# A change to a kernel

A Trainium2 kernel in raw Bass. Each change is traced through the code before it is run; then its result is given, and at the end why.

## The inputs

From the reference program:

~~~python
kernel_name = 'mk_gnn_preln_d4_gnn_r8_937a58'
~~~

The reference program's inputs, by name, type and shape:

~~~text
x: float32 [6250, 128]
src: int32 [100000]
dst: int32 [100000]
edge_attr_3: float32 [100000, 3]
edge_attr_50: float32 [100000, 50]
edge_attr_64: float32 [100000, 64]
edge_weight: float32 [100000]
L0_gnn_W_lin: float32 [128, 128]
L0_gnn_b_lin: float32 [128]
L0_gnn_W_att: float32 [256, 4]
L0_gnn_b_att: float32 [4]
L1_gnn_Wdesc: float32 [128, 64]
L1_gnn_Wi: float32 [128, 128]
L1_gnn_bi: float32 [128]
L1_gnn_Wj: float32 [128, 128]
L1_gnn_bj: float32 [128]
L1_gnn_Wri1: float32 [3, 128, 128]
L1_gnn_bri1: float32 [3, 128]
L1_gnn_Wri2: float32 [3, 128, 128]
L1_gnn_bri2: float32 [3, 128]
L1_gnn_Wd: float32 [128, 128]
L1_gnn_bd: float32 [128]
L1_gnn_u: float32 [128]
L1_gnn_Wra1: float32 [2, 128, 128]
L1_gnn_bra1: float32 [2, 128]
L1_gnn_Wra2: float32 [2, 128, 128]
L1_gnn_bra2: float32 [2, 128]
L2_gnn_msg_w: float32 [256, 128]
L2_gnn_msg_b: float32 [128]
L2_gnn_msg_g: float32 [128]
L2_gnn_msg_beta: float32 [128]
L2_gnn_upd_w: float32 [256, 128]
L2_gnn_upd_b: float32 [128]
L2_gnn_upd_g: float32 [128]
L2_gnn_upd_beta: float32 [128]
L2_gnn_gate_w: float32 [128, 1]
L2_gnn_gate_b: float32 [1]
L3_gnn_mlp_w1: float32 [128, 50]
L3_gnn_mlp_b1: float32 [128]
L3_gnn_mlp_w2: float32 [128, 128]
L3_gnn_mlp_b2: float32 [128]
L3_gnn_lin1_w: float32 [128, 128]
L3_gnn_lin2_w: float32 [128, 128]
L3_gnn_lin2_b: float32 [128]
~~~

## The kernel

This version passes the check below. Parts that the changes do not touch are left out, as marked.

~~~python
from contextlib import ExitStack
import concourse.bass as bass
from concourse import mybir
ALU = mybir.AluOpType
ACT = mybir.ActivationFunctionType
F32 = mybir.dt.float32
BF16 = mybir.dt.bfloat16
I32 = mybir.dt.int32
AX = mybir.AxisListType.X
P = 128
N = 6250
E = 100000
NB = -(-N // P)
NP = NB * P
GT = 8
T = 784
EP = T * P
PAD_KEY = NP - 1
SLOTS = T + NB - 1
G = 4
STEPS = SLOTS // G
H = 128
HEADS = 4
A50, A64, A3 = 50, 64, 3
C64 = A50
CM = A50 + A64
NREC = CM + A3 + 1
W_DST, W_SRC, W_POS, W_SJ = NREC, NREC + 1, NREC + 2, NREC + 4
RING = 8
SPARE = 16
QUAD = 4
META = 8
# ... lines 33 to 38 left out
MATS = ["W_lin", "Wi", "Wj", "Wri1_0", "Wri1_1", "Wri1_2", "Wri2_0", "Wri2_1", "Wri2_2", "Wd", "Wra1_0", "Wra1_1",
        "Wra2_0", "Wra2_1", "msg_top", "msg_bottom", "upd_top", "upd_bottom", "lin1", "lin2", "mlp_w2", "mlp_w1",
        "Wdesc", "W_att"]
VECS = ["bi", "bri1_0", "bri1_1", "bri1_2", "bri2_0", "bri2_1", "bri2_2", "bd", "u", "bra1_0", "bra1_1", "bra2_0",
# ... lines 43 to 48 stand in the diff
        self.i, self.half, self.par, self.fourth, self.quad, self.ring = i, half, par, fourth, quad, ring
class Chain:
    def __init__(self, eng, sem):
        self.eng, self.sem = eng, sem
        self.done, self.loop, self.per = 0, None, 0
# ... lines 54 to 57 left out
    def wait(self, back=0):
        n = self.done - back
        if n <= 0:
            return
        self.eng.wait_ge(self.sem, n if self.loop is None else self.loop * self.per + n)
def run_steps(eng, chain, stages, n, unroll=2):
# ... lines 64 to 67 left out
    def one(r, k=None):
# ... lines 69 to 88 left out
        before = chain.done
        one(first + u)
        chain.per = chain.per + chain.done - before if u else chain.done - before
# ... lines 92 to 102 left out
def wait_step(eng, sem, st, back=0):
    v = st.i + (1 - back)
    if isinstance(v, int) and v <= 0:
        return
    eng.wait_ge(sem, v)
def take_waits(eng, tally):
    eng.sem_inc(tally, 1)
def wait_load(eng, sems, st, n):
    eng.wait_ge(sems[st.par], st.half * (16 * n) + 16 * n)
def wait_quad(eng, r, name, st, n):
    eng.wait_ge(r[f"{name}{st.quad}"], st.fourth * (16 * n) + 16 * n)
# ... lines 114 to 123 left out
def dram(kn, name, shape, dt=F32):
    return kn.nc.dram_tensor(name, shape, dt, kind="Internal").ap()
def phase(kn, name, build, psums=(), sbufs=(), sems=(), pairs=()):
# ... lines 127 to 150 left out
def setup(kn, ctx):
    nc = kn.nc
    def sb(name, shape, dt=F32):
        return ctx.enter_context(nc.sbuf_tensor(name, shape, dt))
    kn.X = sb("x_nodes", [P, NB, H])
    kn.ident = sb("ident", [P, P])
    kn.identb = sb("identb", [P, P], BF16)
    kn.ones = sb("ones", [P, P])
    kn.before = sb("before", [P, P])
    kn.beforeb = sb("beforeb", [P, P], BF16)
    kn.iota = sb("iota", [P, P])
    kn.iotab = sb("iotab", [P, P], BF16)
# ... lines 163 to 170 stand in the diff
    kn.local = sb("local", [P, 2, SLOTS])
    kn.tile_of = sb("tile_of", [P, SLOTS])
def node_buffers(kn, ctx):
    def sb(name, shape, dt=F32):
        return ctx.enter_context(kn.nc.sbuf_tensor(name, shape, dt))
    kn.place = sb("k_place", [P, SLOTS], I32)
    kn.src_of = sb("k_src_of", [P, SLOTS], I32)
    kn.dst_of = sb("k_dst_of", [P, SLOTS], I32)
    kn.wt = sb("k_wt", [P, SLOTS])
    kn.cut = sb("k_cut", [P, SLOTS])
    kn.W = sb("k_weights", [P, len(MATS), H])
    kn.V = sb("k_vectors", [P, len(VECS)])
    kn.R = sb("k_rows", [P, len(ROWS), H])
    kn.Hn = sb("h_nodes", [P, NB, H])
    kn.AC = sb("acc", [P, NB, H])
    kn.TB = sb("table", [P, NB, H])
    kn.MT = sb("spare", [P, NB, H])
def flat(kn, t):
    return t[:, :, :].rearrange("p b h -> p (b h)")
def constants(kn):
    ins = kn.ins
    def build(r):
        def gpsimd(e, ch):
# ... lines 194 to 196 left out
            ch(e.tensor_copy(kn.iota[:, :], r["ii"][:, :]))
            e.tensor_copy(kn.pcol[:, :], r["ip"][:, :]).then_inc(r["ready"], 1)
        def vector(e, ch):
# ... lines 200 to 205 stand in the diff
            ch(e.tensor_copy(kn.iotab[:, :], kn.iota[:, :]))
            ch(e.tensor_scalar(kn.ident[:, :], kn.iota[:, :], kn.pcol[:, 0:1], None, ALU.is_equal))
            ch(e.tensor_scalar(kn.before[:, :], kn.iota[:, :], kn.pcol[:, 0:1], None, ALU.is_gt))
# ... lines 209 to 212 left out
        def sync(e, ch):
            full = (N // P) * P
            e.dma_start(kn.X[:, 0:N // P, :], ins["x"][0:full, :].rearrange("(b p) h -> p b h", p=P)).then_inc(r["ld"], 16)
            e.dma_start(kn.X[0:N - full, N // P, :], ins["x"][full:N, :]).then_inc(r["ld"], 16)
            e.wait_ge(r["ld"], 32)
        def scalar(e, ch):
            pass
        return dict(gpsimd=gpsimd, vector=vector, sync=sync)
    def build0(r):
        def vector(e, ch):
            ch(e.memset(kn.X[:, NB - 1, :], 0.0))
            ch.wait()
        return dict(vector=vector)
    phase(kn, "clear", build0)
    phase(kn, "const", build, sbufs=[("ii", [P, P], I32), ("ip", [P, 1], I32)], sems=["ready", "ld"])
def split_keys(kn):
    kn.lo_rows = dram(kn, "lo_rows", (2, EP), BF16)
    kn.khi = kn.keys_ctx.enter_context(kn.nc.sbuf_tensor("khi", [P, 2, T], F32))
    kn.klo = kn.keys_ctx.enter_context(kn.nc.sbuf_tensor("klo", [P, 2, T], F32))
    kn.kin = kn.keys_ctx.enter_context(kn.nc.sbuf_tensor("kin", [P, 2, T], I32))
    kn.klob = kn.keys_ctx.enter_context(kn.nc.sbuf_tensor("klob", [P, 2, T], BF16))
    kn.khib = kn.keys_ctx.enter_context(kn.nc.sbuf_tensor("khib", [P, 2, T], BF16))
# ... lines 235 to 255 left out
        return dict(sync=sync, vector=vector)
    phase(kn, "keys", build, sbufs=[("lin", [P, 2, T], I32), ("linb", [P, 2, T], BF16), ("a", [P, 2, T], I32),
                                     ("b", [P, 2, T], I32), ("c", [P, 2, T], I32)], sems=["ld", "lo", "st"])
def one_hots(kn, e, r, st, what, at=None):
    at = st.par if at is None else at
    w = P if what == "lo" else NB
    src = kn.klob if what == "lo" else kn.khib
    tiles = src[:, :, bass.ds(st.i * GT, GT)]
    return e.tensor_tensor(r["oh" + what][:, at, :, :, :], tiles.unsqueeze(3).to_broadcast([P, 2, GT, w]),
                           kn.iotab[:, None, None, 0:w].to_broadcast([P, 2, GT, w]), ALU.is_equal)
# ... lines 266 to 269 left out
            def hot(st):
                wait_step(e, r["pe"], st, 2)
                one_hots(kn, e, r, st, "lo")
                one_hots(kn, e, r, st, "hi").then_inc(r["hot"], 1)
# ... lines 274 to 288 left out
        return dict(vector=vector, tensor=tensor)
# ... lines 290 to 305 left out
                        ins = e.matmul(r["tiles"][:, q, h, 0:half], kn.ones[:, :],
                                       r["lt"][:, q, c, h * half:(h + 1) * half], start=(c == 0), stop=(c == nt - 1))
# ... lines 308 to 349 left out
                    ch(e.tensor_copy(kn.slot_reg[64 * q:64 * q + 32, cols], r["tiles"][0:32, q, h, 0:half]))
# ... lines 351 to 353 left out
                ch(e.tensor_copy(kn.tile_of[:, h * half:(h + 1) * half], r["tiles"][:, 1, h, 0:half]))
# ... lines 355 to 359 left out
        return dict(tensor=tensor, gpsimd=gpsimd, vector=vector)
# ... lines 361 to 365 left out
               sems=["sums", "iota", "less", "counted"])
def sort(kn):
    n = T // GT
    rec_tiles = kn.ins["rec"].rearrange("(t p) c -> p t c", p=P)
    kn.sorted = dram(kn, "sorted_records", (EP, P))
# ... lines 371 to 383 left out
            ch(e.tensor_copy(r["before"][:, 1, :, :, GT], kn.start[:, :, :]))
# ... lines 385 to 391 left out
                e.tensor_scalar(r["ohT"][:, st.par, :, :], r["rows"][:, st.par, :, :], kn.pcol[:, 0:1], None,
                                ALU.is_equal).then_inc(r["hot"], 1)
# ... lines 394 to 405 left out
                ch(e.tensor_tensor_scan(r["before"][:, st.par, :, :, :].rearrange("p q k t -> p (q k t)"),
                                        r["keep"][:, :, :, :].rearrange("p q k t -> p (q k t)"),
                                        r["own"][:, st.par, :, :, :].rearrange("p q k t -> p (q k t)"),
                                        0.0, ALU.mult, ALU.add))
# ... lines 410 to 418 left out
                ch(e.tensor_copy(r["rec"][:, st.par, :, W_DST:W_SRC + 1].rearrange("p t q -> p q t"), tiles))
# ... lines 420 to 422 left out
                ch(e.tensor_copy(r["idx"][:, st.par, :], r["pos"][:, 0, :]))
                e.tensor_scalar(r["rec"][:, st.par, :, W_POS], r["pos"][:, 1, :], 0.0, None, ALU.add
                                ).then_inc(r["placed"], 1)
# ... lines 426 to 434 left out
            def load_records(st):
                wait_free(e, r["sent"], st, GT)
                e.dma_start(r["rec"][:, st.par, :, 0:NREC], rec_tiles[:, bass.ds(st.i * GT, GT), :]
                            ).then_inc(r["rec_ld"][st.par], 16)
# ... lines 439 to 484 left out
        return dict(sync=sync, vector=vector, scalar=scalar, tensor=tensor, gpsimd=gpsimd)
    phase(kn, "sort", build, psums=[("same", [P, 4, 4, P], F32), ("rank", [P, 2, GT, 64], F32), ("count", [P, 2, BANK], F32)],
               sbufs=[("rows", [P, 2, 2, GT * P], BF16), ("rec", [P, 2, GT, P], F32), ("ohlo", [P, 2, 2, GT, P], BF16),
# ... lines 488 to 491 left out
               sems=["cleared", "hot_part", "hot", "counted", "own_ok", "scanned", "same_done", "masked", "ranked", "placed"],
               pairs=["ld", "rec_ld", "sent"])
def slot_columns(kn):
# ... lines 495 to 498 left out
    def build(r):
        def sync(e, ch):
            for n, t in ((kn.W, kn.ins["mats"]), (kn.V, kn.ins["vecs"])):
                e.dma_start(n[tuple([slice(None)] * len(t.shape))], t).then_inc(r["wld"], 16)
            e.dma_start(kn.R[:, :, :].rearrange("p r h -> p (r h)"),
                        kn.ins["rows"].to_broadcast([P, len(ROWS) * H])).then_inc(r["wld"], 16)
            for c in range(T // chunk):
                e.dma_start(meta[:, c * chunk:(c + 1) * chunk, :], srt[:, c * chunk:(c + 1) * chunk, CM:CM + META]
# ... lines 507 to 512 stand in the diff
                tiles = slot_values(kn, e, kn.slot_regs["vector"], st, 0)
                for j in range(G):
                    ch(e.tensor_copy(r["m"][:, bass.ds((st.i * G + j) * META, META)],
# ... lines 516 to 518 left out
            e.wait_ge(r["other_half"], 1)
# ... lines 520 to 525 left out
            e.wait_ge(r["spare"], 1)
            ch(e.tensor_copy(dump[:, :], r["ispare"][:, :]))
            ch.wait()
            ch(e.scalar_tensor_tensor(a[:, :], kn.local[:, 0, :], 0.0, a[:, :], ALU.is_ge, ALU.mult))
            ch(e.tensor_tensor(b[:, :], m[:, :, 6], dump[:, :], ALU.subtract))
            ch.wait()
# ... lines 532 to 538 stand in the diff
        def scalar(e, ch):
            e.wait_ge(r["ld"], 16 * (T // chunk))
            def pick(st):
                tiles = slot_values(kn, e, kn.slot_regs["scalar"], st, 0, STEPS // 2)
                for j in range(G):
                    ch(e.activation(r["m"][:, bass.ds((st.i * G + j + SLOTS // 2) * META, META)],
                                    meta[:, bass.ds(tiles[j], 1), :].rearrange("p a c -> p (a c)"), ACT.Copy))
# ... lines 546 to 554 stand in the diff
    i = VECS.index(name)
    return kn.V[:, i:i + 1]
def row(kn, name):
    return kn.R[:, ROWS.index(name), :]
def block(kn, t, b):
    return flat(kn, t)[:, bass.ds(b * P, P)]
def layernorm(kn, name, src=None, dst=None, func=ACT.Relu):
    src, dst = src or kn.X, dst or kn.Hn
    def build(r):
        def vector(e, ch):
            def stats(st):
                ch(e.bn_stats(r["six"][:, bass.ds(st.i * 6, 6)], block(kn, src, st.i)))
# ... lines 567 to 571 left out
            mv = r["mv"][:, :].rearrange("p (b k) -> p b k", k=2)
            e.tensor_copy(r["var"][:, :], mv[:, :, 1]).then_inc(r["var_ok"], 1)
            e.wait_ge(r["std"], 1)
            ch(e.reciprocal(r["rstd"][:, :], r["var"][:, :]))
            ch.wait()
            e.scalar_tensor_tensor(r["shift"][:, :], mv[:, :, 0], -1.0, r["rstd"][:, :], ALU.mult, ALU.mult
                                   ).then_inc(r["scales"], 1)
        def scalar(e, ch):
# ... lines 580 to 582 left out
            def norm(st):
                ch(e.activation(block(kn, dst, st.i), block(kn, src, st.i), func,
                                bias=r["shift"][:, bass.ds(st.i, 1)], scale=r["rstd"][:, bass.ds(st.i, 1)]))
            run_steps(e, ch, [(norm, 0)], NB)
            ch.wait()
        return dict(vector=vector, scalar=scalar)
    phase(kn, name, build, sbufs=[("six", [P, 6 * NB], F32), ("mv", [P, 2 * NB], F32), ("var", [P, NB], F32),
                                   ("rstd", [P, NB], F32), ("shift", [P, NB], F32)],
               sems=["var_ok", "std", "scales"])
# ... lines 592 to 594 left out
            def turn(st):
                wait_step(e, r["fetched"], st)
                wait_step(e, r["hT_ok"], st, 2)
                e.transpose(r["pA"][:, st.par, 0:P], r["hb"][:, st.par, :], kn.ident[:, :]).then_inc(r["turned"], 1)
# ... lines 599 to 635 left out
                e.tensor_tensor(kn.sij[:, bass.ds(st.i * 2 * HEADS, 2 * HEADS)], r["pD"][:, st.par, 0:2 * HEADS],
                                row(kn, "b_att")[:, 0:2 * HEADS], ALU.add).then_inc(r["s_ok"], 1)
# ... lines 638 to 647 left out
            e.scalar_tensor_tensor(r["at"][:, :], r["none"][:, :], BIG, kn.start[:, 1, :], ALU.mult, ALU.add
                                   ).then_inc(r["rows_ok"], 1)
        def sync(e, ch):
            e.wait_ge(r["rows_ok"], 1)
            e.dma_start(kn.firsts.rearrange("(p c) k -> p (c k)", p=P), flat(kn, kn.MT)).then_inc(r["zeroed"], 16)
            e.wait_ge(r["zeroed"], 16)
# ... lines 654 to 660 left out
        return dict(tensor=tensor, scalar=scalar, vector=vector, sync=sync, gpsimd=gpsimd)
    kn.firsts = dram(kn, "firsts", (EP, 8))
# ... lines 663 to 668 left out
def hot_stage(kn, e, r, q, free, back=2, iota=None):
    iota = kn.iota if iota is None else iota
    def hot(st):
        wait_step(e, free, st, back)
        for j in range(G):
            ins = e.tensor_scalar(r["oh"][:, st.par, j, :], iota[:, :],
                                  kn.local[:, q, bass.ds(st.i * G + j, 1)], None, ALU.is_equal)
        ins.then_inc(r["hot"], 1)
# ... lines 677 to 684 left out
        e.activation(one_hot(st), one_hot(st), ACT.Relu, bias=kn.ones[:, 0:1], scale=-1.0).then_inc(r["hot"], 1)
    return hot
def turn_hot_stage(kn, e, r, banks=2, ident=None):
    ident = kn.ident if ident is None else ident
    def turn(st):
        wait_step(e, r["hot"], st)
        wait_step(e, r["ohT_ok"], st, banks)
        for j in range(G):
            ins = e.transpose(r["pT"][:, st.par % banks, j, :], r["oh"][:, st.par, j, :], ident[:, :])
        ins.then_inc(r["turned"], 1)
    return turn
def copy_hot_stage(kn, e, r, used, banks=2):
# ... lines 697 to 702 left out
def slot_values(kn, e, regs, st, which, first=0):
    e.load(regs, kn.slot_reg[which:which + 1, bass.ds(st.i * G + first * G, G)])
    return [e.snap(g, min_val=0, max_val=(T if which % 64 == 0 else NB) - 1) for g in regs]
# ... lines 706 to 714 left out
            ins = e.tensor_tensor(acc, acc, r["pR"][:, st.par, j, :], ALU.add)
# ... lines 716 to 879 left out
        def scalar(e, ch):
            e.wait_ge(r["diffs"], 1)
            ch(e.activation(d0, d0, ACT.Exp))
            ch(e.activation(d1, d1, ACT.Exp))
            e.activation(r["mm"][:, :], r["mm"][:, :], ACT.Exp).then_inc(r["exps"], 1)
# ... lines 885 to 935 left out
def idx_stage(kn, e, r, columns, sems, n=G):
    def idx(st):
        wait_free(e, r[sems], st, n)
        e.tensor_copy(r["idx"][:, st.par, :], columns[:, bass.ds(st.i * G, G)]).then_inc(r["idx_ok"], 1)
    return idx
# ... lines 941 to 970 left out
        def scalar(e, ch):
            def exp(st):
                wait_step(e, r["a_ok"], st)
                e.activation(r["a"][:, st.par, :, :], r["a"][:, st.par, :, :], ACT.Exp).then_inc(r["exp_ok"], 1)
            run_steps(e, ch, [(exp, 0)], STEPS)
# ... lines 976 to 1014 left out
        def sync(e, ch):
            for c in range(T // chunk):
                e.dma_start(m[:, c * chunk:(c + 1) * chunk, :], recs[:, c * chunk:(c + 1) * chunk, CM:CM + 6]
                            ).then_inc(r["ld"], 16)
            e.wait_ge(r["ld"], 16 * (T // chunk))
# ... lines 1020 to 1096 left out
        def scalar(e, ch):
            run_steps(e, ch, [(fetch_stage(kn, e, r, kn.Hn), 0)], NB)
        def tensor(e, ch):
            def turn(st):
                wait_step(e, r["fetched"], st)
                wait_step(e, r["copied"], st, 2)
                e.transpose(r["pA"][:, st.par, 0:P], r["hb"][:, st.par, :], kn.ident[:, :]).then_inc(r["turned"], 1)
            run_steps(e, ch, [(turn, 0)], NB)
# ... lines 1105 to 1116 left out
    def exp(st):
        wait(st)
        ch(e.activation(part(r, st), part(r, st), ACT.Exp))
    def log(st):
        e.activation(part(r, st), part(r, st), ACT.Ln, bias=kn.half1[:, 0:1], scale=0.5).then_inc(done, 1)
# ... lines 1122 to 1125 left out
    def minus_abs(st):
        e.scalar_tensor_tensor(part(r, st), sec(kn, src, st), -1.0, sec(kn, src, st), ALU.mult, ALU.min
                               ).then_inc(done, 1)
# ... lines 1129 to 1168 left out
        def scalar(e, ch):
            log_sections(kn, e, ch, r, lambda st: wait_step(e, r["n1"], st), r["log1"])
            if w1:
                log_sections(kn, e, ch, r, lambda st: wait_step(e, r["n2"], st), r["log2"])
        def tensor(e, ch):
            if w1:
                run_steps(e, ch, [(product_stage(kn, e, w1, kn.MT, r["ssp1"], r["n2"], r["p"], r["lin_ok"]), 0)], NSEC)
            run_steps(e, ch, [(product_stage(kn, e, w2, inner, r["ssp2" if w1 else "ssp1"], r["done"], r["q"],
                                             r["out_ok"]), 0)], NSEC)
# ... lines 1178 to 1188 left out
        def scalar(e, ch):
            log_sections(kn, e, ch, r, lambda st: wait_step(e, r["n1"], st), r["log1"])
            log_sections(kn, e, ch, r, lambda st: wait_step(e, r["n2"], st), r["log2"])
        def tensor(e, ch):
            run_steps(e, ch, [(product_stage(kn, e, "Wi", kn.MT, r["ssp1"], r["n2"], r["p"], r["lin_ok"]), 0)], NSEC)
# ... lines 1194 to 1198 left out
        def scalar(e, ch):
            run_steps(e, ch, [(fetch_stage(kn, e, r, kn.MT, used="lin_ok"), 0)], NB)
            e.wait_ge(r["n1"], NB)
            log_sections(kn, e, ch, r, lambda st: None, r["log1"])
# ... lines 1203 to 1239 left out
        def sync(e, ch):
            run_steps(e, ch, [(load_records(kn, e, r, C64, A64, r["rec_turned"]), 0)], STEPS)
# ... lines 1242 to 1293 left out
        def vector(e, ch):
            run_steps(e, ch, [(biased_stage(kn, e, ch, r, dst, b, r["n1"]), 0)], NSEC)
            run_steps(e, ch, [(ssp_stage(kn, e, r, dst, dst, r["log1"], r["ssp1"]), 0)], NSEC)
            e.wait_ge(r["ssp1"], NSEC)
        def scalar(e, ch):
            log_sections(kn, e, ch, r, lambda st: wait_step(e, r["n1"], st), r["log1"])
# ... lines 1300 to 1316 left out
        def scalar(e, ch):
            run_steps(e, ch, [(fetch_stage(kn, e, r, src), 0)], NB)
        def tensor(e, ch):
            def turn(st):
                wait_step(e, r["fetched"], st)
                wait_step(e, r["added"], st, 2)
                e.transpose(r["pA"][:, st.par, 0:P], r["hb"][:, st.par, :], kn.ident[:, :]).then_inc(r["turned"], 1)
            run_steps(e, ch, [(turn, 0)], NB)
# ... lines 1325 to 1339 left out
def tables(kn, name, w_table, w_rows=None, bias=None, rows=None, stored=None):
    def build(r):
        def tensor(e, ch):
            def turn(st):
                wait_step(e, r["fetched"], st)
                wait_step(e, r["hT_ok"], st, 2)
                e.transpose(r["pA"][:, st.par, 0:P], r["hb"][:, st.par, :], kn.ident[:, :]).then_inc(r["turned"], 1)
# ... lines 1347 to 1360 left out
        def vector(e, ch):
            def out(st):
# ... lines 1363 to 1366 left out
                e.tensor_copy(block(kn, kn.TB, st.i), r["pB"][:, st.par, 0:P]).then_inc(r["tab_ok"], 1)
            run_steps(e, ch, [(out, 0)], NB)
            e.wait_ge(r["tab_ok"], NB)
        def sync(e, ch):
            def store(st):
                wait_step(e, r["tab_ok"], st)
                e.dma_start(rows[bass.ds(st.i * P, P), :], r["a"][:, st.par, :]).then_inc(r["st"][st.par], 16)
# ... lines 1374 to 1376 left out
        def sync_table(e, ch):
            out = stored.rearrange("(b p) h -> p b h", p=P)
            for c in range(7):
                e.wait_ge(r["tab_ok"], 7 * (c + 1))
                e.dma_start(out[:, 7 * c:7 * (c + 1), :], kn.TB[:, 7 * c:7 * (c + 1), :]).then_inc(r["st"][0], 16)
            e.wait_ge(r["st"][0], 16 * 7)
        return dict(tensor=tensor, scalar=scalar, vector=vector, sync=sync if w_rows else sync_table)
# ... lines 1384 to 1480 stand in the diff
            ch(e.tensor_scalar(r["f"][:, :], kn.count[:, 0, :], 1e-8, None, ALU.add))
            ch(e.tensor_scalar(r["valid"][:, :], kn.count[:, 0, :], 0.0, None, ALU.is_gt))
            ch.wait()
# ... lines 1484 to 1487 left out
            def mean(st):
                wait_step(e, r["turned"], st, 2)
# ... lines 1490 to 1497 left out
        def tensor(e, ch):
            def turn(st):
# ... lines 1500 to 1503 left out
                e.transpose(r["pA"][:, st.par, P:2 * P], r["mb"][:, st.par, :], kn.ident[:, :]).then_inc(r["turned"], 1)
# ... lines 1505 to 1518 left out
    phase(kn, "l2u", build, psums=[(n, [P, 2, BANK], F32) for n in ("pA", "pC")],
               sbufs=[("hb", [P, 2, P], F32), ("mb", [P, 2, P], F32), ("T", [P, 2, 2 * P], F32), ("f", [P, NB], F32),
                      ("valid", [P, NB], F32)],
               sems=["fetched", "mean_ok", "turned", "T_ok", "lin_ok", "out_ok"])
def l2_close(kn):
    X, Hn, MT, AC = (t[:, :, :] for t in (kn.X, kn.Hn, kn.MT, kn.AC))
    def over(name):
        return row(kn, name).unsqueeze(1).to_broadcast([P, NB, H])
    def build(r):
        def vector(e, ch):
# ... lines 1529 to 1535 left out
            e.tensor_scalar(r["z"][:, :], r["z"][:, :], row(kn, "gate_b")[:, 0:1], None, ALU.add).then_inc(r["z_ok"], 1)
# ... lines 1537 to 1546 left out
        def scalar(e, ch):
            e.wait_ge(r["z_ok"], 1)
            e.activation(r["z"][:, :], r["z"][:, :], ACT.Exp, scale=-1.0).then_inc(r["exp_ok"], 1)
# ... lines 1550 to 1581 stand in the diff
                wait_step(e, r["hot"], st)
                wait_step(e, r["prod_ok"], st)
                wait_step(e, r["added"], st, 2)
                for j in range(G):
# ... lines 1586 to 1627 stand in the diff
                wait_step(e, r["summed"], st, 2)
                e.tensor_tensor(r["prod"][:, st.par, :, :], r["pW"][:, st.par, :, :],
                                row(kn, "mlp_b2").unsqueeze(1).to_broadcast([P, G, H]), ALU.add).then_inc(r["w_ok"], 1)
                wait_load(e, r["got"], st, G)
# ... lines 1632 to 1648 stand in the diff
        def sync(e, ch):
            full = (N // P) * P
            e.dma_start(kn.out[0:full, :].rearrange("(b p) h -> p b h", p=P), kn.X[:, 0:N // P, :]).then_inc(r["st"], 16)
            e.dma_start(kn.out[full:N, :], kn.X[0:N - full, N // P, :]).then_inc(r["st"], 16)
            e.wait_ge(r["st"], 32)
        return dict(sync=sync)
    phase(kn, "store", build, sems=["st"])
def layout(inp):
# ... lines 1657 to 1660 left out
    rec = np.zeros((EP, NREC), np.float32)
# ... lines 1662 to 1681 left out
            v[f"b{k}_{i}"] = f["L1_gnn_b" + k][i]
    att = f["L0_gnn_W_att"]
    m["W_att"] = np.concatenate([att[:H], att[H:]], axis=1)
# ... lines 1685 to 1690 stand in the diff
    for n in ("msg_b", "msg_g", "msg_beta", "upd_b", "upd_g", "upd_beta"):
        w[n] = f["L2_gnn_" + n]
    a["rows"] = np.zeros((1, len(ROWS) * H), np.float32)
# ... lines 1694 to 1696 left out
def build_program(nc, ins, out, upto="all", dump=None):
    kn = Buffers()
    kn.nc, kn.ins, kn.out = nc, ins, out
    kn.tally = nc.alloc_semaphore("tally")
    kn.slot_regs = {n: [e.alloc_register(f"slot{j}") for j in range(G)]
                    for n, e in (("vector", nc.vector), ("tensor", nc.tensor), ("scalar", nc.scalar), ("sync", nc.sync))}
    with ExitStack() as ctx:
        setup(kn, ctx)
        constants(kn)
        with ExitStack() as keys_ctx:
# ... lines 1707 to 1713 left out
                dump(kn, "start", kn.start[:, :, :]); dump(kn, "slot", kn.slot_reg[:, :]); return
            sort(kn)
            if upto == "sort":
# ... lines 1717 to 1722 stand in the diff
            l0_nodes(kn)
            l0_scores(kn)
            if upto == "l0s":
# ... lines 1726 to 1783 left out
~~~

## The check

Each version is built for the chip and then run in the instruction-level simulator with its race detector on. The run must end, and the outputs must be finite and agree with the reference within bounds. A version can fail by a data race, a semaphore race, a deadlock, NaN or inf, wrong values, a read of memory that it has not written, or a refusal by the build. The simulator fills memory that was never written with NaN and refuses most reads of bytes that still belong to an earlier tile. The race detector takes semaphore waits and drains, with what follows from them, as order. Queue order serves between TensorE's matmuls and transposes, except in the row-tile case below; on another engine it does not order a compute instruction's write after an earlier compute instruction's read, whatever the distance. It also counts as data races, when nothing orders them, two engines on one PSUM bank and 32-partition quadrant, reads included; two matmuls from different row tiles of one tiling mode into one bank and quadrant; and two Pool instructions in which different Q7 cores both read or both write the same 16 partitions, the cores being counted from each operand's start partition. A wait on an engine's compute instruction covers its earlier compute instructions. Most reads of SBUF or PSUM bytes last written under another tensor's name are refused, padding included.

## Change 1, to the kernel above

~~~diff
--- before.py
+++ after.py
@@ -43,6 +43,8 @@
         "bra2_1", "mlp_b1", "lin2_b"]
 ROWS = ["b_lin", "bj", "msg_b", "msg_g", "msg_beta", "upd_b", "upd_g", "upd_beta", "gate_w", "mlp_b2", "b_att", "gate_b"]
 BANK = 512
+LN2 = 0.6931471805599453
+CAP = 20.0
 assert SLOTS % (2 * G) == 0 and T % GT == 0 and NP % SEC == 0 and EP < BIG
 class Step:
     def __init__(self, i, half, par, fourth, quad, ring):
@@ -163,8 +165,10 @@
     kn.pcol = sb("pcol", [P, 1])
     kn.zero1 = sb("zero1", [P, 1])
     kn.half1 = sb("half1", [P, 1])
+    kn.cap1 = sb("cap1", [P, 1])
     kn.eps1 = sb("eps1", [P, 1])
     kn.hp1 = sb("half_pi", [P, 1])
+    kn.softcols = sb("softcols", [P, 2])
     kn.start = sb("start", [P, 2, NB])
     kn.count = sb("count", [P, 2, NB])
     kn.slot_reg = sb("slot_reg", [P, SLOTS], I32)
@@ -200,6 +204,7 @@
             ch(e.memset(kn.ones[:, :], 1.0))
             ch(e.memset(kn.zero1[:, :], 0.0))
             ch(e.memset(kn.half1[:, :], 0.5))
+            ch(e.memset(kn.cap1[:, :], CAP))
             ch(e.memset(kn.eps1[:, :], EPS))
             ch(e.memset(kn.hp1[:, :], 1.5707963267948966))
             e.wait_ge(r["ready"], 1)
@@ -507,6 +512,12 @@
                             ).then_inc(r["ld"], 16)
             e.wait_ge(r["ld"], 16 * (T // chunk))
             e.wait_ge(r["wld"], 48)
+            e.wait_ge(r["row_ok"], 1)
+            out = kn.dst_local.rearrange("(s p) -> s p", p=P)
+            e.dma_start(out[0:6 * P, :].rearrange("(c s) p -> s c p", s=P),
+                        r["lrow"][:, 0:6 * P].rearrange("s (c p) -> s c p", p=P)).then_inc(r["wld"], 16)
+            e.dma_start(out[6 * P:SLOTS, :], r["lrow"][0:SLOTS - 6 * P, 6 * P:7 * P]).then_inc(r["wld"], 16)
+            e.wait_ge(r["wld"], 80)
         def vector(e, ch):
             e.wait_ge(r["ld"], 16 * (T // chunk))
             def pick(st):
@@ -532,7 +543,18 @@
             ch(e.tensor_tensor(a[:, :], b[:, :], a[:, :], ALU.mult))
             ch.wait()
             ch(e.tensor_tensor(kn.place[:, :], a[:, :], dump[:, :], ALU.add))
-            ch.wait()
+            e.tensor_scalar(b[:, :], kn.local[:, 0, :], -1.0, 255.0, ALU.max, ALU.min).then_inc(r["clipped"], 1)
+            e.wait_ge(r["turned"], 1)
+            ch(e.tensor_copy(r["lrow"][:, 0:4 * P], r["pk"][:, 0, :]))
+            ch(e.tensor_copy(r["lrow"][:, 4 * P:6 * P], r["pk"][:, 1, 0:2 * P]))
+            e.tensor_copy(r["lrow"][0:SLOTS - 6 * P, 6 * P:7 * P], r["pk"][0:SLOTS - 6 * P, 1, 2 * P:3 * P]).then_inc(r["row_ok"], 1)
+            ch.wait()
+        def tensor(e, ch):
+            e.wait_ge(r["clipped"], 1)
+            for c in range(7):
+                n = min(P, SLOTS - c * P)
+                ins = e.transpose(r["pk"][0:n, c // 4, (c % 4) * P:(c % 4 + 1) * P], b[:, c * P:c * P + n], kn.ident[:, :])
+            ins.then_inc(r["turned"], 1)
         def gpsimd(e, ch):
             e.iota(r["ispare"][:, :], [[0, SLOTS // SPARE], [P, SPARE]], base=EP, channel_multiplier=1
                    ).then_inc(r["spare"], 1)
@@ -546,9 +568,11 @@
             run_steps(e, ch, [(pick, 0)], STEPS // 2)
             ch.wait()
             e.sem_inc(r["other_half"], 1)
-        return dict(sync=sync, vector=vector, scalar=scalar, gpsimd=gpsimd)
-    phase(kn, "slots", build, sbufs=[("m", [P, SLOTS * META], F32), ("ispare", [P, SLOTS], I32)],
-               sems=["ld", "wld", "other_half", "spare"])
+        return dict(sync=sync, vector=vector, scalar=scalar, gpsimd=gpsimd, tensor=tensor)
+    kn.dst_local = dram(kn, "dst_local", (SLOTS * P,), BF16)
+    phase(kn, "slots", build, psums=[("pk", [P, 2, BANK], F32)],
+               sbufs=[("lrow", [P, 7 * P], BF16), ("m", [P, SLOTS * META], F32), ("ispare", [P, SLOTS], I32)],
+               sems=["ld", "wld", "other_half", "spare", "clipped", "turned", "row_ok"])
 def mat(kn, name, rows=P):
     return kn.W[0:rows, MATS.index(name), :]
 def vec(kn, name):
@@ -1384,97 +1408,112 @@
     phase(kn, name, build, psums=[(n, [P, 2, BANK], F32) for n in ("pA", "pB", "pC")],
                sbufs=[(n, [P, 2, P], F32) for n in ("hb", "hT", "a")],
                sems=["fetched", "turned", "hT_ok", "lin_ok", "tab_ok"], pairs=["st"])
+def center(kn):
+    def build(r):
+        def vector(e, ch):
+            rows = (mat(kn, "msg_top"), mat(kn, "msg_bottom"), row(kn, "msg_b"))
+            for k, t in enumerate(rows):
+                ch(e.tensor_reduce(r["sum"][:, k:k + 1], t, AX, ALU.add))
+            ch.wait()
+            ch(e.tensor_scalar(r["sum"][:, :], r["sum"][:, :], 1.0 / H, None, ALU.mult))
+            ch.wait()
+            for k, t in enumerate(rows):
+                ch(e.tensor_scalar(t, t, r["sum"][:, k:k + 1], None, ALU.subtract))
+            ch(e.tensor_scalar(kn.softcols[:, 0:1], vec(kn, "mlp_b1"), -1.0, CAP, ALU.mult, ALU.add))
+            ch(e.tensor_scalar(kn.softcols[:, 1:2], vec(kn, "mlp_b1"), -LN2, None, ALU.add))
+            ch.wait()
+        return dict(vector=vector)
+    phase(kn, "center", build, sbufs=[("sum", [P, 3], F32)])
 def l2_edges(kn):
-    def one_hot(st, j):
-        return flat(kn, kn.MT)[:, bass.ds((st.ring * G + j) * P, P)]
-    def one_hots_of(st):
-        return flat(kn, kn.MT)[:, bass.ds(st.ring * G * P, G * P)].rearrange("p (j c) -> p j c", j=G)
-    def build(r):
+    def build(r):
+        def sync(e, ch):
+            def load(st):
+                wait_step(e, r["turned"], st, 4)
+                e.dma_start(r["lrow"][:, st.quad, :],
+                            kn.dst_local[None, bass.ds(st.i * (G * P), G * P)].to_broadcast([P, G * P])
+                            ).then_inc(r[f"ld{st.quad}"], 16)
+            run_steps(e, ch, [(load, 0)], STEPS, QUAD)
         def gpsimd(e, ch):
-            run_steps(e, ch, [(gather_stage(kn, e, r, kn.l2_rows, H, r["v_ok"]), 0)], STEPS, RING)
-        def tensor(e, ch):
-            def turn(st):
-                wait_step(e, r["hot"], st)
-                wait_step(e, r["ohT_ok"], st, 2)
-                for j in range(G):
-                    ins = e.transpose(r["pT"][:, st.par, j, :], one_hot(st, j), kn.ident[:, :])
-                ins.then_inc(r["turned"], 1)
+            run_steps(e, ch, [(gather_stage(kn, e, r, kn.l2_rows, H, r["v_ok"]), 0)], STEPS, QUAD)
+        def tensor(e, ch):
             def v(st):
                 blocks = slot_values(kn, e, kn.slot_regs["tensor"], st, 32)
                 wait_load(e, r["got"], st, G)
-                wait_step(e, r["normed"], st, 4)
+                wait_step(e, r["scaled"], st, 4)
                 e.matmul(r["pV"][:, st.quad, :, :].rearrange("p j c -> p (j c)"), kn.ident[:, :],
                          r["rows"][:, st.quad, :, :].rearrange("p j c -> p (j c)"), start=True, stop=False,
                          skip_group_check=True)
-                wait_step(e, r["ohT_ok"], st)
+                wait_step(e, r["turned"], st)
                 for j in range(G):
                     ins = e.matmul(r["pV"][:, st.quad, j, :], r["ohT"][:, st.par, j, :], block(kn, kn.TB, blocks[j]),
                                    start=False, stop=(j == G - 1), skip_group_check=True)
                 ins.then_inc(r["v_ok"], 1)
             def add(st):
                 wait_step(e, r["z_ok"], st)
+                wait_step(e, r["hot"], st)
                 wait_step(e, r["added"], st, 2)
                 for j in range(G):
-                    ins = e.matmul(r["pR"][:, st.par, j, :], one_hot(st, j), r["z"][:, st.quad, j, :],
+                    ins = e.matmul(r["pR"][:, st.par, j, :], r["oh"][:, st.quad, j, :], r["z"][:, st.quad, j, :],
                                    start=True, stop=True)
                 ins.then_inc(r["summed"], 1)
-            run_steps(e, ch, [(turn, 1), (v, 2), (add, 6)], STEPS, RING)
-        def scalar(e, ch):
-            def root(st):
-                wait_step(e, r["stats"], st)
-                e.activation(r["std"][:, st.par, :], r["mv"][:, st.par, :, 1], ACT.Sqrt, bias=kn.eps1[:, 0:1]
-                             ).then_inc(r["std_ok"], 1)
-            def norm(st):
-                wait_step(e, r["scales"], st)
+            run_steps(e, ch, [(add, 6), (v, 2)], STEPS, QUAD)
+        def scalar(e, ch):
+            def square(st):
+                wait_step(e, r["v_ok"], st)
+                wait_step(e, r["std_ok"], st, 2)
+                for j in range(G):
+                    ch(e.activation(r["sq"][:, j, :], r["pV"][:, st.quad, j, :], ACT.Square, scale=H ** -0.5,
+                                    accum_out=r["var"][:, st.par, j:j + 1]))
+                ch.wait()
+                e.activation(r["std"][:, st.par, :], r["var"][:, st.par, :], ACT.Sqrt, bias=kn.eps1[:, 0:1]
+                             ).then_inc(r["squared"], 1)
+            def relu(st):
+                wait_step(e, r["affine"], st)
+                e.activation(r["z"][:, st.quad, :, :], r["z"][:, st.quad, :, :], ACT.Relu).then_inc(r["z_ok"], 1)
+            run_steps(e, ch, [(relu, 5), (square, 3)], STEPS, QUAD)
+        def vector(e, ch):
+            def turned(st):
+                wait_quad(e, r, "ld", st, 1)
+                wait_step(e, r["v_ok"], st, 2)
+                e.tensor_scalar(r["ohT"][:, st.par, :, :].rearrange("p j c -> p (j c)"), r["lrow"][:, st.quad, :],
+                                kn.pcol[:, 0:1], None, ALU.is_equal).then_inc(r["turned"], 1)
+            def std(st):
+                wait_step(e, r["squared"], st)
+                wait_step(e, r["scaled"], st, 2)
+                e.reciprocal(r["rstd"][:, st.par, :], r["std"][:, st.par, :]).then_inc(r["std_ok"], 1)
+            def affine(st):
+                wait_step(e, r["std_ok"], st)
                 wait_step(e, r["summed"], st, 4)
                 for j in range(G):
-                    ins = e.activation(r["z"][:, st.quad, j, :], r["pV"][:, st.quad, j, :], ACT.Identity,
-                                       bias=r["shift"][:, st.par, j:j + 1], scale=r["rstd"][:, st.par, j:j + 1])
-                ins.then_inc(r["normed"], 1)
-            hot = scalar_hot_stage(kn, e, ch, r, 0, one_hots_of, r["summed"], RING)
-            run_steps(e, ch, [(root, 3), (norm, 4), (copy_hot_stage(kn, e, r, r["v_ok"]), 1), (hot, 0)], STEPS, RING)
-        def vector(e, ch):
-            def stats(st):
-                wait_step(e, r["v_ok"], st)
-                wait_step(e, r["normed"], st, 2)
-                ch.wait()
-                for j in range(G):
-                    ch(e.bn_stats(r["six"][:, st.par, j, :], r["pV"][:, st.quad, j, :]))
-                ch.wait()
-                take_waits(e, kn.tally)
-                for j in range(G):
-                    ins = e.bn_aggr(r["mv"][:, st.par, j, :], r["six"][:, st.par, j, :])
+                    ins = e.scalar_tensor_tensor(r["z"][:, st.quad, j, :], r["pV"][:, st.quad, j, :],
+                                                 r["rstd"][:, st.par, j:j + 1], row(kn, "msg_g"), ALU.mult, ALU.mult)
                     if j < G - 1:
                         ch(ins)
-                ins.then_inc(r["stats"], 1)
-            def scales(st):
-                wait_step(e, r["std_ok"], st)
-                wait_step(e, r["normed"], st, 2)
-                ch(e.reciprocal(r["rstd"][:, st.par, :], r["std"][:, st.par, :]))
-                ch.wait()
-                e.scalar_tensor_tensor(r["shift"][:, st.par, :], r["mv"][:, st.par, :, 0], -1.0, r["rstd"][:, st.par, :],
-                                       ALU.mult, ALU.mult).then_inc(r["scales"], 1)
-            def act(st):
-                wait_step(e, r["normed"], st)
+                ins.then_inc(r["scaled"], 1)
+                ch.wait()
+                wait_step(e, r["scaled"], st)
                 z = r["z"][:, st.quad, :, :]
-                ch(e.tensor_tensor(z, z, row(kn, "msg_g").unsqueeze(1).to_broadcast([P, G, H]), ALU.mult))
-                ch.wait()
-                ch(e.tensor_tensor(z, z, row(kn, "msg_beta").unsqueeze(1).to_broadcast([P, G, H]), ALU.add))
-                ch.wait()
+                e.tensor_tensor(z, z, row(kn, "msg_beta").unsqueeze(1).to_broadcast([P, G, H]), ALU.add
+                                ).then_inc(r["affine"], 1)
+            def hot(st):
+                wait_step(e, r["summed"], st, 4)
                 for j in range(G):
-                    ins = e.tensor_scalar(r["z"][:, st.quad, j, :], r["z"][:, st.quad, j, :], 0.0,
-                                          kn.wt[:, bass.ds(st.i * G + j, 1)], ALU.max, ALU.mult)
-                ins.then_inc(r["z_ok"], 1)
-            run_steps(e, ch, [(scales, 4), (stats, 3), (act, 5), (idx_stage(kn, e, r, kn.src_of, "got"), 0),
-                              (add_stage(kn, e, ch, r, 0), 7)], STEPS, RING)
+                    ins = e.tensor_scalar(r["oh"][:, st.quad, j, :], kn.iota[:, :],
+                                          kn.local[:, 0, bass.ds(st.i * G + j, 1)],
+                                          kn.wt[:, bass.ds(st.i * G + j, 1)], ALU.is_equal, ALU.mult)
+                    if j < G - 1:
+                        ch(ins)
+                ins.then_inc(r["hot"], 1)
+            run_steps(e, ch, [(add_stage(kn, e, ch, r, 0), 7), (std, 4), (hot, 4), (affine, 4),
+                              (idx_stage(kn, e, r, kn.src_of, "got"), 0), (turned, 1)], STEPS, QUAD)
             e.wait_ge(r["added"], STEPS)
-        return dict(gpsimd=gpsimd, tensor=tensor, scalar=scalar, vector=vector)
-    phase(kn, "l2e", build, psums=[("pT", [P, 2, G, P], F32), ("pV", [P, 4, G, P], F32), ("pR", [P, 2, G, P], F32)],
-               sbufs=[("rows", [P, 4, G, H], F32), ("ohT", [P, 2, G, P], F32),
-                      ("z", [P, 4, G, H], F32), ("six", [P, 2, G, 6], F32), ("mv", [P, 2, G, 2], F32),
-                      ("std", [P, 2, G], F32), ("rstd", [P, 2, G], F32), ("shift", [P, 2, G], F32), ("idx", [P, 2, G], I32)],
-               sems=["idx_ok", "hot", "turned", "ohT_ok", "v_ok", "stats", "std_ok", "scales", "normed", "z_ok",
-                     "summed", "added"], pairs=["got"])
+        return dict(sync=sync, gpsimd=gpsimd, tensor=tensor, scalar=scalar, vector=vector)
+    phase(kn, "l2e", build, psums=[("pV", [P, 4, G, P], F32), ("pR", [P, 2, G, P], F32)],
+               sbufs=[("rows", [P, 4, G, H], F32), ("lrow", [P, 4, G * P], BF16), ("ohT", [P, 2, G, P], F32),
+                      ("oh", [P, 4, G, P], F32), ("z", [P, 4, G, H], F32), ("sq", [P, G, H], F32),
+                      ("var", [P, 2, G], F32), ("std", [P, 2, G], F32), ("rstd", [P, 2, G], F32), ("idx", [P, 2, G], I32)],
+               sems=["idx_ok", "turned", "v_ok", "squared", "std_ok", "scaled", "affine", "z_ok", "hot", "summed", "added"]
+               + [f"ld{j}" for j in range(4)], pairs=["got"])
 def l2_update(kn):
     def build(r):
         def vector(e, ch):
@@ -1550,32 +1589,46 @@
         return dict(vector=vector, scalar=scalar)
     phase(kn, "l2c", build, sbufs=[("z", [P, NB], F32), ("g", [P, NB], F32)], sems=["z_ok", "exp_ok"])
 def l3_edges(kn):
-    ring = lambda t, st: flat(kn, t)[:, bass.ds(st.ring * G * P, G * P)]
-    hidden, logs = kn.TB, kn.MT
+    wide = 64
     def build(r):
         def sync(e, ch):
-            run_steps(e, ch, [(load_records(kn, e, r, 0, A50, r["rec_turned"]), 0)], STEPS)
+            def load(st):
+                tiles = slot_values(kn, e, kn.slot_regs["sync"], st, 64)
+                wait_step(e, r["rec_turned"], st, 2)
+                for j in range(G):
+                    e.dma_start(r["rec"][:, st.par, j, 0:A50], kn.by_src_rec[bass.ds(tiles[j] * P, P), 0:A50]
+                                ).then_inc(r["ld"][st.par], 16)
+            e.wait_ge(r["cleared"], 1)
+            run_steps(e, ch, [(load, 0)], STEPS)
         def gpsimd(e, ch):
-            run_steps(e, ch, [(gather_stage(kn, e, r, kn.l3_rows, H, r["prod_ok"]), 0)], STEPS, RING)
+            run_steps(e, ch, [(gather_stage(kn, e, r, kn.l3_rows, H, r["prod_ok"]), 0)], STEPS, QUAD)
         def tensor(e, ch):
             def turn_rec(st):
                 wait_load(e, r["ld"], st, G)
-                wait_step(e, r["dT_ok"], st, 1)
+                wait_step(e, r["dT_ok"], st, 2)
                 take_waits(e, kn.tally)
-                for j in range(G):
-                    ins = e.transpose(r["pD"][0:A50, j, :], r["rec"][:, st.par, j, :], kn.ident[:, :])
+                for u in range(2):
+                    ins = e.transpose(r["pD"][:, st.par, u * P:(u + 1) * P],
+                                      r["rec"][:, st.par, 2 * u:2 * u + 2, :].rearrange("p j c -> p (j c)"),
+                                      kn.ident[:, :])
                 ins.then_inc(r["rec_turned"], 1)
-            def hid(st):
+            def hidden(st, h):
+                at = slice(h * wide, h * wide + A50)
+                return e.matmul(r["pH"][:, st.par, h * 2 * P:(h + 1) * 2 * P], kn.W[at, MATS.index("mlp_w1"), :],
+                                r["dT"][at, st.par, :, :].rearrange("p u c -> p (u c)"), start=True, stop=True)
+            def even(st):
                 wait_step(e, r["dT_ok"], st)
-                wait_step(e, r["y_ok"], st, 2)
-                e.matmul(r["pH"][:, st.par, :], mat(kn, "mlp_w1", A50),
-                         r["dT"][0:A50, st.par, :, :].rearrange("p j c -> p (j c)"), start=True, stop=True
-                         ).then_inc(r["h_done"], 1)
-            def mults(st):
+                wait_step(e, r["s_ok"], st, 2)
+                hidden(st, 0).then_inc(r["even"], 1)
+            def odd(st):
+                wait_step(e, r["even"], st)
+                hidden(st, 1).then_inc(r["h_done"], 1)
+            def filt(st):
                 wait_step(e, r["s_ok"], st)
                 wait_step(e, r["w_ok"], st, 2)
                 for j in range(G):
-                    ins = e.matmul(r["pW"][:, st.par, j, :], ring(hidden, st)[:, j * P:(j + 1) * P], mat(kn, "mlp_w2"),
+                    at = (j % 2) * 2 + j // 2
+                    ins = e.matmul(r["pW"][:, st.par, j, :], r["s"][:, st.par, at * P:(at + 1) * P], mat(kn, "mlp_w2"),
                                    start=True, stop=True)
                 ins.then_inc(r["w_done"], 1)
             def add(st):
@@ -1586,42 +1639,37 @@
                     ins = e.matmul(r["pR"][:, st.par, j, :], r["prod"][:, st.par, j, :], r["oh"][:, st.par, j, :],
                                    start=True, stop=True)
                 ins.then_inc(r["summed"], 1)
-            run_steps(e, ch, [(turn_rec, 0), (hid, 1), (mults, 6), (add, 7)], STEPS, RING)
-        def scalar(e, ch):
+            run_steps(e, ch, [(even, 1), (add, 5), (filt, 3), (odd, 1), (turn_rec, 0)], STEPS)
+        def scalar(e, ch):
+            e.preload_act_table_set("natural_log_exp_and_others")
             def copy_rec(st):
                 wait_step(e, r["rec_turned"], st)
                 wait_step(e, r["h_done"], st, 2)
-                e.activation(r["dT"][0:A50, st.par, :, :], r["pD"][0:A50, :, :], ACT.Copy).then_inc(r["dT_ok"], 1)
-            def y(st):
+                e.activation(r["dT"][:, st.par, :, :].rearrange("p u c -> p (u c)"), r["pD"][:, st.par, 0:2 * P], ACT.Copy).then_inc(r["dT_ok"], 1)
+            def soft(st):
                 wait_step(e, r["h_done"], st)
-                wait_step(e, r["w_done"], st, RING)
-                e.activation(ring(hidden, st), r["pH"][:, st.par, :], ACT.Identity, bias=vec(kn, "mlp_b1")
-                             ).then_inc(r["y_ok"], 1)
-            def exp(st):
-                wait_step(e, r["n_ok"], st)
-                e.activation(ring(logs, st), ring(logs, st), ACT.Exp).then_inc(r["e_ok"], 1)
-            def log(sts):
-                for st in sts:
-                    wait_step(e, r["e_ok"], st)
-                    e.activation(ring(logs, st), ring(logs, st), ACT.Ln, bias=kn.half1[:, 0:1], scale=0.5
-                                 ).then_inc(r["l_ok"], 1)
-            run_steps(e, ch, [(copy_rec, 0), (y, 1), (exp, 1), (log, QUAD, QUAD)], STEPS, RING)
-        def vector(e, ch):
-            def minus_abs(st):
-                wait_step(e, r["y_ok"], st)
-                wait_step(e, r["s_ok"], st, RING)
-                e.scalar_tensor_tensor(ring(logs, st), ring(hidden, st), -1.0, ring(hidden, st), ALU.mult, ALU.min
-                                       ).then_inc(r["n_ok"], 1)
+                wait_step(e, r["s_ok"], st, 2)
+                t = r["soft"][:, st.par, :]
+                ch(e.activation(t, r["pH"][:, st.par, :], ACT.Relu, bias=kn.softcols[:, 0:1], scale=-1.0))
+                ch.wait()
+                ch(e.activation(t, t, ACT.Exp, bias=kn.cap1[:, 0:1], scale=-1.0))
+                ch.wait()
+                e.activation(t, t, ACT.Ln, bias=kn.half1[:, 0:1], scale=0.5).then_inc(r["log_ok"], 1)
+            run_steps(e, ch, [(soft, 1), (copy_rec, 0)], STEPS)
+        def vector(e, ch):
             def ssp(st):
-                wait_step(e, r["l_ok"], st)
-                e.scalar_tensor_tensor(ring(hidden, st), ring(hidden, st), 0.0, ring(logs, st), ALU.max, ALU.add
-                                       ).then_inc(r["s_ok"], 1)
+                wait_step(e, r["log_ok"], st)
+                wait_step(e, r["w_done"], st, 2)
+                e.scalar_tensor_tensor(r["s"][:, st.par, :], r["pH"][:, st.par, :], kn.softcols[:, 1:2],
+                                       r["soft"][:, st.par, :], ALU.add, ALU.max).then_inc(r["s_ok"], 1)
             def hot(st):
                 wait_step(e, r["summed"], st, 2)
                 for j in range(G):
                     ins = e.tensor_scalar(r["oh"][:, st.par, j, :], kn.iota[:, :],
                                           kn.local[:, 1, bass.ds(st.i * G + j, 1)],
                                           kn.cut[:, bass.ds(st.i * G + j, 1)], ALU.is_equal, ALU.mult)
+                    if j < G - 1:
+                        ch(ins)
                 ins.then_inc(r["hot"], 1)
             def prod(st):
                 wait_step(e, r["w_done"], st)
@@ -1632,17 +1680,19 @@
                 wait_step(e, r["w_ok"], st)
                 e.tensor_tensor(r["prod"][:, st.par, :, :], r["prod"][:, st.par, :, :], r["rows"][:, st.quad, :, :],
                                 ALU.mult).then_inc(r["prod_ok"], 1)
+            e.memset(r["rec"][:, :, :, :], 0.0).then_inc(r["cleared"], 1)
             ch(e.memset(kn.AC[:, :, :], 0.0))
             ch.wait()
-            run_steps(e, ch, [(minus_abs, 1), (ssp, 5), (idx_stage(kn, e, r, kn.dst_of, "got"), 4), (hot, 6), (prod, 7),
-                              (add_stage(kn, e, ch, r, 1), 8)], STEPS, RING)
+            run_steps(e, ch, [(add_stage(kn, e, ch, r, 1), 6), (hot, 4), (prod, 4),
+                              (idx_stage(kn, e, r, kn.dst_of, "got"), 0), (ssp, 2)], STEPS, QUAD)
             e.wait_ge(r["added"], STEPS)
         return dict(sync=sync, tensor=tensor, scalar=scalar, vector=vector, gpsimd=gpsimd)
-    phase(kn, "l3e", build, psums=[("pD", [P, G, P], F32), ("pH", [P, 2, BANK], F32), ("pW", [P, 2, G, P], F32),
+    phase(kn, "l3e", build, psums=[("pD", [P, 2, BANK], F32), ("pH", [P, 2, BANK], F32), ("pW", [P, 2, G, P], F32),
                                     ("pR", [P, 2, G, P], F32)],
-               sbufs=[("rec", [P, 2, G, A50], F32), ("oh", [P, 2, G, P], F32), ("rows", [P, 4, G, H], F32),
-                      ("dT", [A50, 2, G, P], F32), ("prod", [P, 2, G, P], F32), ("idx", [P, 2, G], I32)],
-               sems=["hot", "rec_turned", "dT_ok", "h_done", "y_ok", "n_ok", "e_ok", "l_ok", "s_ok",
+               sbufs=[("rec", [P, 2, G, wide], F32), ("oh", [P, 2, G, P], F32), ("rows", [P, 4, G, H], F32),
+                      ("dT", [P, 2, 2, P], F32), ("prod", [P, 2, G, P], F32), ("soft", [P, 2, BANK], F32),
+                      ("s", [P, 2, BANK], F32), ("idx", [P, 2, G], I32)],
+               sems=["cleared", "hot", "even", "rec_turned", "dT_ok", "h_done", "log_ok", "s_ok",
                      "w_done", "w_ok", "prod_ok", "idx_ok", "summed", "added"], pairs=["ld", "got"])
 def store(kn):
     def build(r):
@@ -1685,6 +1735,8 @@
     a["mats"] = np.zeros((P, len(MATS), H), np.float32)
     for i, n in enumerate(MATS):
         a["mats"][:m[n].shape[0], i, :m[n].shape[1]] = m[n]
+        if n == "mlp_w1":
+            a["mats"][64:64 + A50, i, :] = m[n]
     a["vecs"] = np.ascontiguousarray(np.stack([v[n] for n in VECS], axis=1))
     w = {"b_lin": f["L0_gnn_b_lin"], "bj": f["L1_gnn_bj"], "mlp_b2": f["L3_gnn_mlp_b2"], "b_att": f["L0_gnn_b_att"],
          "gate_w": f["L2_gnn_gate_w"][:, 0], "gate_b": f["L2_gnn_gate_b"]}
@@ -1717,6 +1769,7 @@
                 dump(kn, "srt", kn.sorted); return
         node_buffers(kn, ctx)
         slot_columns(kn)
+        center(kn)
         with ExitStack() as l0:
             kn.sij = l0.enter_context(nc.sbuf_tensor("sij", [P, NB * 2 * HEADS], F32))
             layernorm(kn, "ln0")
~~~

### Trace

1. The hunks, in order.
- `LN2`, `CAP`; SBUF `cap1`, `softcols`; a memset of `cap1`.
- `slots` sync: waits `row_ok`, stores `lrow` to DRAM `dst_local`, `wld` up to 80.
- `slots` vector: the closing `ch.wait()` moves down; a `tensor_scalar` writes `b` (`clipped`); three copies `pk` to `lrow` (`row_ok`). A new tensor block makes seven transposes into `pk` (`turned`).
- New phase `center`: `sum`, `msg_top`, `msg_bottom`, `msg_b`, `softcols`.
- `l2_edges` rewritten: `lrow`, `ld0`..`ld3`, `ohT`, `oh`, `sq`, `var`, `std`, `rstd`, `z`, `pV`, `pR`; `pT` goes.
- `l3_edges` rewritten: `rec` 64 wide, `pD` two banks, matmuls `even` and `odd` into `pH`, `soft`, `s`.
- `layout` copies `mlp_w1` to rows 64..113; `center(kn)` is called.

2. Constants. NB = 49, SLOTS = 784 + 48 = 832, STEPS = 208. The transposes have n = 128 for c = 0..5 and 832 − 768 = 64 for c = 6. `c // 4` puts c = 0..3 in bank 0 and c = 4..6 in bank 1, columns 0..383. The copies read bank 0 whole, bank 1 columns 0..255, and partitions 0..63 of columns 256..383. Each of those was written by a transpose.

3. Is the new write of `b` ordered after the last read of `b`? The vector stream runs:
- `ch(e.tensor_tensor(b[:, :], m[:, :, 6], dump[:, :], ALU.subtract))`, then `ch.wait()`
- `ch(e.tensor_tensor(a[:, :], b[:, :], a[:, :], ALU.mult))` reads `b`, then `ch.wait()`
- `ch(e.tensor_tensor(kn.place[:, :], a[:, :], dump[:, :], ALU.add))` reads `a` and `dump`
- `e.tensor_scalar(b[:, :], kn.local[:, 0, :], ...)` writes `b`.

The `ch.wait()` after the multiply covers the read of `b` and earlier vector writes. The instruction in between does not touch `b`, provided `a`, `b` and `dump` are distinct views; their definitions are left out. The moved `ch.wait()` still covers `kn.place`. The last copy is not on the chain, but sync waits `row_ok`, then `wld` = 48 + 32 = 80.

4. `wld` counts. Sync waits for 48 before issuing the two stores, so 48 can only come from the three loads. `row_ok` sits on the last of three vector copies and covers the first two. −1..255 is exact in bf16, and both DMA sides are BF16, so no cast is asked of the sync queue.

5. `center`. Reduce, `ch.wait()`, scale, `ch.wait()`, subtract in place, `ch.wait()`. Centring each weight row and the bias makes each message zero-mean over H. `Square` with `scale=H ** -0.5` then sums to the variance. How `accum_out` resets between the four activations is not in the printed lines.

6. `l2e`, PSUM bank `pV[:, st.quad]` (4 × 128 fp32, one bank per slot). For step 5, slot 1: `v` waits `scaled >= 2` (step 1's reads done). `square` waits `v_ok >= 6`. `affine` waits `std_ok >= 6`, which follows `squared >= 6`, which follows `ch.wait()` on the four Square reads. TensorE, ScalarE and VectorE therefore take the bank in turn. `pR` is guarded by `added`, back 2. Banks total 4 + 2 = 6.

7. `l2e`, SBUF reuse.
- `lrow` slot: `load` step 4 waits `turned >= 1`.
- `ohT`: `turned` step 2 waits `v_ok >= 1`.
- `var`, `std`: `square` step 2 waits `std_ok >= 1`, after the Sqrt and the reciprocal of step 0.
- `rstd`: `std` step 2 waits `scaled >= 1`; that increment covers the three earlier reads.
- `z`, `oh`: both wait `summed`, back 4. The `msg_beta` add waits its own `scaled`.
- `sq` is rewritten each step after the previous step's `ch.wait()`.

Lags on tick k: `v` handles k−2, `square` k−3, `std`, `hot` and `affine` k−4, `relu` k−5, `add` k−6. `turned` (k−1) needs `v_ok` of k−3, from the previous tick. `hot` (k−4) needs `summed` of k−8. No cycle forms. `gather_stage` and `run_steps` are left out, so the effect of `QUAD` there cannot be traced.

8. `l3e` loads. `cleared` orders the DMAs after the memset of `rec`. Columns 50..63 stay zero, so `dT` rows 50..63 and 114..127 are written. `slot_values(..., 64)` loads partition 64, written by `slot_reg[64 * q:64 * q + 32, ...]` at q = 1. `pD` slot reuse waits `dT_ok`, back 2; `copy_rec` waits `h_done`, back 2. Banks total 2 + 2 + 2 + 2 = 8, the limit.

9. Do `even` and `odd` collide? `even` takes operands from partition 0 and `odd` from partition 64, so they are different row tiles, and both write bank `pH[:, st.par]`. The Trainium skill, "PSUM — Partial Sum Buffer", states that different row tiles may not access one bank together. `odd` has `wait_step(e, r["even"], st)`, which orders it after `even` completes. The reverse pair is `odd` step 0 against `even` step 2, same bank: `even` waits `s_ok >= 1`, which follows `log_ok`, then `h_done`. `odd` step 0 and `even` step 1 use different banks. The second `start=True` clears bits only, and nothing accumulates.

10. Layout. Transpose u holds tile 2u in rows 0..49 and tile 2u+1 in rows 64..113. Column blocks of `pH` are then tiles 0, 2, 1, 3. `at = (j % 2) * 2 + j // 2` gives 0, 2, 1, 3 for j = 0..3, which matches.

11. Values. With y = x + b: Relu gives t = max(20 − y, 0), Exp gives e^min(y, 20), Ln gives ln(0.5 + 0.5·e^min(y, 20)). `ssp` takes the maximum with y − ln 2, which is below softplus − ln 2 for y < 20 and equals it to fp32 above. e^20 is finite.

12. `pH` readers. ScalarE reads in the first activation of `soft`; VectorE reads after `log_ok`, two `ch.wait()` later. `ssp` has one PSUM input, and its SBUF operands start at partition 0. `soft` step 2 waits `s_ok >= 1`; `ssp` step 2 waits `w_done >= 1`.

13. `l3e` lags. Tensor tick k issues `even` (k−1) first. It needs `dT_ok` from scalar tick k−1 and `s_ok` of k−3 from vector tick k−1. `add` (k−5) needs vector tick k−1. `prod` (k−4) needs `filt` from tick k−1. Vector unrolls by `QUAD` and tensor by 2; the waits use `st.i`. `preload_act_table_set` is a builder call on which the Trainium skill does not say; the set named holds Exp and Ln.

14. Weighing. No printed line shows an unordered pair, a wait cycle or a wrong index. The riskiest new access is the pair of row-tile matmuls into one `pH` bank, closed by `wait_step(e, r["even"], st)`. Remaining doubt lies in the left-out helpers and in `accum_out`. The forecast is a pass.

Verdict before the run: it passes the check (chance of passing: 62 in 100).

### Result

The version passed the check. It also gave the right result on a Trainium2 chip.

## Why change 1 passed

A near version failed with a data race:

~~~text
PsumBankConflict: PSUM bank conflict (core 0): PE WRITE(l3e_pH) and the earlier PE WRITE(l3e_pH) both use PSUM bank 1, partitions 0-31, and nothing orders them: the earlier instruction is PE instruction #15768 and engine PE is only synchronized with PE instructions through #15767. PSUM collision: two Tensor Engine matmuls from different row tiles (stationary operands at SBUF partitions 0 and 64, tiling mode 64x128) write the same PSUM bank quadrant (partitions 0-127 and 0-127) without ordering. The PE array runs different row tiles of one tiling mode concurrently; on trn2 this is NRT error 1004 (PSUM_COLLISION) at 4 or more fp32 columns per matmul and silently wrong sums at 1-2 columns.
[cut]
~~~

From that version to this one (the hunks that bear on the fault; one other is left out):

~~~diff
--- before.py
+++ after.py
@@ -1609,16 +1609,19 @@
                 take_waits(e, kn.tally)
                 for u in range(2):
-                    ins = e.transpose(r["pD"][:, st.par, u, :],
+                    ins = e.transpose(r["pD"][:, st.par, u * P:(u + 1) * P],
                                       r["rec"][:, st.par, 2 * u:2 * u + 2, :].rearrange("p j c -> p (j c)"),
                                       kn.ident[:, :])
                 ins.then_inc(r["rec_turned"], 1)
-            def hid(st):
+            def hidden(st, h):
+                at = slice(h * wide, h * wide + A50)
+                return e.matmul(r["pH"][:, st.par, h * 2 * P:(h + 1) * 2 * P], kn.W[at, MATS.index("mlp_w1"), :],
+                                r["dT"][at, st.par, :, :].rearrange("p u c -> p (u c)"), start=True, stop=True)
+            def even(st):
                 wait_step(e, r["dT_ok"], st)
                 wait_step(e, r["s_ok"], st, 2)
-                for h in range(2):
-                    at = slice(h * wide, h * wide + A50)
-                    ins = e.matmul(r["pH"][:, st.par, h * 2 * P:(h + 1) * 2 * P], kn.W[at, MATS.index("mlp_w1"), :],
-                                   r["dT"][at, st.par, :, :].rearrange("p u c -> p (u c)"), start=True, stop=True)
-                ins.then_inc(r["h_done"], 1)
+                hidden(st, 0).then_inc(r["even"], 1)
+            def odd(st):
+                wait_step(e, r["even"], st)
+                hidden(st, 1).then_inc(r["h_done"], 1)
             def filt(st):
                 wait_step(e, r["s_ok"], st)
@@ -1637,5 +1640,5 @@
                                    start=True, stop=True)
                 ins.then_inc(r["summed"], 1)
-            run_steps(e, ch, [(add, 5), (filt, 3), (hid, 1), (turn_rec, 0)], STEPS)
+            run_steps(e, ch, [(even, 1), (add, 5), (filt, 3), (odd, 1), (turn_rec, 0)], STEPS)
         def scalar(e, ch):
             e.preload_act_table_set("natural_log_exp_and_others")
@@ -1685,10 +1688,10 @@
             e.wait_ge(r["added"], STEPS)
         return dict(sync=sync, tensor=tensor, scalar=scalar, vector=vector, gpsimd=gpsimd)
-    phase(kn, "l3e", build, psums=[("pD", [P, 2, 2, P], F32), ("pH", [P, 2, BANK], F32), ("pW", [P, 2, G, P], F32),
+    phase(kn, "l3e", build, psums=[("pD", [P, 2, BANK], F32), ("pH", [P, 2, BANK], F32), ("pW", [P, 2, G, P], F32),
                                     ("pR", [P, 2, G, P], F32)],
                sbufs=[("rec", [P, 2, G, wide], F32), ("oh", [P, 2, G, P], F32), ("rows", [P, 4, G, H], F32),
                       ("dT", [P, 2, 2, P], F32), ("prod", [P, 2, G, P], F32), ("soft", [P, 2, BANK], F32),
                       ("s", [P, 2, BANK], F32), ("idx", [P, 2, G], I32)],
-               sems=["cleared", "hot", "rec_turned", "dT_ok", "h_done", "log_ok", "s_ok",
+               sems=["cleared", "hot", "even", "rec_turned", "dT_ok", "h_done", "log_ok", "s_ok",
                      "w_done", "w_ok", "prod_ok", "idx_ok", "summed", "added"], pairs=["ld", "got"])
 def store(kn):
~~~

The tightest place is the pair of `mlp_w1` matmuls in `l3_edges`. `hidden(st, 0)` takes operands from partition 0 and `hidden(st, 1)` from partition 64, so they are different row tiles. Both write `pH[:, st.par]`, one bank of 512 fp32 columns, at 0..255 and 256..511. The rule comes from the Trainium skill, "PSUM — Partial Sum Buffer": different row tiles may not use one bank at once, and software must order them. The message agrees and adds that the array runs such tiles concurrently.

In the near version `hid` issued both in `for h in range(2):` and only the last carried `h_done`, so queue order alone lay between them. The message names two PE writes of `l3e_pH`, stationary operands at partitions 0 and 64, the earlier one (#15768) not yet synchronized. That is the h = 0 and h = 1 pair of one step, since `wait_step(e, r["s_ok"], st, 2)` already stood before the next use of the bank there.

This version splits them. `hidden(st, 0).then_inc(r["even"], 1)` fires on completion, and `odd` opens with `wait_step(e, r["even"], st)`. The reverse pair, `odd` step 0 against `even` step 2, is closed by `wait_step(e, r["s_ok"], st, 2)`, which follows `log_ok` and `h_done`. The old kernel had one 50-row matmul per bank and no such pair. The correct chip run is the evidence for hardware.

The trace in hindsight. The forecast was right. Step 9 decided it: it named the two row tiles on one `pH` bank and the closing `wait_step(e, r["even"], st)`, the pair the near version left unordered. Step 3 rested on left-out definitions of `a`, `b` and `dump`. Steps 7 and 13 rested on left-out parts of `run_steps`, on `gather_stage` and on `add_stage`, which must raise the `added` that the `pR` guard of step 6 waits for. Step 5 left `accum_out` open and step 13 left `preload_act_table_set` open. The pass and the correct chip result settle both for this kernel and these inputs.

To carry over. When a change packs operands at partitions 0 and 64 so that two matmuls run as different row tiles, check whether their outputs share a PSUM bank, even at disjoint columns. If they do, in one quadrant and one tiling mode, look for a semaphore wait or an explicit drain between them in both directions: within a step, and when the bank is reused.
